# A change to a kernel

A Trainium2 kernel in raw Bass. Each change is traced through the code before it is run; then its result is given, and at the end why.

## The inputs

From the reference program:

~~~python
kernel_name = 'mk_gnn_resnorm_d4_gnn_r16_5ad15f'
~~~

The reference program's inputs, by name, type and shape:

~~~text
x: float32 [3125, 128]
src: int32 [103125]
dst: int32 [103125]
edge_weight: float32 [103125]
L0_gnn_Wq: float32 [128, 128]
L0_gnn_bq: float32 [128]
L0_gnn_Wk: float32 [128, 128]
L0_gnn_bk: float32 [128]
L0_gnn_Wv: float32 [128, 128]
L0_gnn_bv: float32 [128]
L0_gnn_Wo: float32 [128, 128]
L0_gnn_bo: float32 [128]
L0_gnn_ln1_g: float32 [128]
L0_gnn_ln1_b: float32 [128]
L0_gnn_W1: float32 [128, 512]
L0_gnn_b1: float32 [512]
L0_gnn_W2: float32 [512, 128]
L0_gnn_b2: float32 [128]
L0_gnn_ln2_g: float32 [128]
L0_gnn_ln2_b: float32 [128]
L1_gnn_W_self: float32 [2, 128, 128]
L1_gnn_b_self: float32 [2, 128]
L1_gnn_W_neigh: float32 [2, 128, 128]
L1_gnn_b_neigh: float32 [2, 128]
L1_gnn_layer_bias: float32 [2, 128]
L1_gnn_W_agg: float32 [128, 128]
L1_gnn_b_agg: float32 [128]
L2_gnn_W1l: float32 [128, 128]
L2_gnn_b1l: float32 [128]
L2_gnn_W1r: float32 [128, 128]
L2_gnn_b1r: float32 [128]
L2_gnn_a1: float32 [4, 32]
L2_gnn_c1: float32 [128]
L2_gnn_g1: float32 [128]
L2_gnn_be1: float32 [128]
L2_gnn_W2l: float32 [128, 128]
L2_gnn_b2l: float32 [128]
L2_gnn_W2r: float32 [128, 128]
L2_gnn_b2r: float32 [128]
L2_gnn_a2: float32 [4, 32]
L2_gnn_c2: float32 [128]
L2_gnn_g2: float32 [128]
L2_gnn_be2: float32 [128]
L2_gnn_W3l: float32 [128, 128]
L2_gnn_b3l: float32 [128]
L2_gnn_W3r: float32 [128, 128]
L2_gnn_b3r: float32 [128]
L2_gnn_a3: float32 [1, 128]
L2_gnn_c3: float32 [128]
L2_gnn_g3: float32 [128]
L2_gnn_be3: float32 [128]
L3_gnn_W: float32 [128, 128]
L3_gnn_b: float32 [128]
L3_gnn_gamma: float32 [128]
L3_gnn_beta: float32 [128]
~~~

## The kernel

This version passes the check below. Parts that the changes do not touch are left out, as marked.

~~~python
from contextlib import ExitStack
import concourse.bass as bass
import concourse.mybir as mybir
F32 = mybir.dt.float32
I32 = mybir.dt.int32
ALU = mybir.AluOpType
ACT = mybir.ActivationFunctionType
BF16 = mybir.dt.bfloat16
X_AXIS = mybir.AxisListType.X
P = 128
N_NODES = 3125
N_EDGES = 103125
D = 128
BLOCKS = -(-N_NODES // P)
GROUP = 4
# ... lines 16 to 29 left out
RING_STEPS = 32
# ... lines 31 to 72 left out
PORTIONS = STEPS // PORTION
PORTION_GROUPS = PORTION // GROUP
# ... lines 75 to 82 left out
RING_PORTIONS = 3
# ... lines 84 to 88 left out
        self.sem, self.base = sem, 0
    def at(self, n):
        return n + self.base
# ... lines 92 to 114 left out
        self.eng, self.count, self.n = eng, count, 0
# ... lines 116 to 126 left out
class Sweeps:
    def __init__(self, B, *stages, orders={}, beside=None):
        halves = HALVES if len(stages) > 1 else ((0, GROUPS),)
        turns = [(s, h) for s in range(len(stages)) for h in range(len(halves))]
        def order_of(which):
            return [(step, g) for s, h in orders.get(which, turns) for step in stages[s] if step[1] == which for g in range(*halves[h])]
# ... lines 133 to 181 left out
        (name, e, after, emit), g = self.ordered["tensor"][at]
# ... lines 183 to 187 left out
        for at in self.of_group[self.groups[-1]]:
            self.one(eng, at)
class Loads:
    def __init__(self, B, pairs):
        self.pairs, self.landed = pairs, B.count("load_beside")
    def issue(self, eng):
        for dst, src in self.pairs:
            eng.dma_start(dst, src, allow_slow_non_contiguous=True).then_inc(self.landed.sem, 16)
    def wait(self, eng):
        eng.wait_ge(self.landed.sem, self.landed.at(16 * len(self.pairs)))
    def done(self):
        self.landed.advance(16 * len(self.pairs))
# ... lines 200 to 212 left out
def transpose_steps(B, name, src, dst, after):
    def turn(eng, g):
# ... lines 215 to 220 left out
    return [(name + ".turn", "tensor", after, turn), (name, "scalar", [name + ".turn"], keep)]
# ... lines 222 to 235 left out
def add_step(name, dst, a, b, after, op=ALU.add):
# ... lines 237 to 254 left out
def layernorm_steps(B, name, dst, src, after, gamma=None, beta=None):
# ... lines 256 to 266 left out
        return eng.activation(grp(rs, g, GROUP), var, ACT.Sqrt, bias=B.eps[:, 0:1])
# ... lines 268 to 299 left out
def load(B, pairs):
    landed = B.count("load")
    with B.nc.Block() as block:
        @block.sync
        def _(eng):
            for dst, src in pairs:
                eng.dma_start(dst, src, allow_slow_non_contiguous=True).then_inc(landed.sem, 16)
            eng.wait_ge(landed.sem, landed.at(16 * len(pairs)))
    landed.advance(16 * len(pairs))
# ... lines 309 to 319 left out
class EdgeOrder:
    CHECKS = 3
    def __init__(self, B, ctx, tab, dst_f, step_f, ones):
# ... lines 323 to 331 left out
        self.before, self.after = B.sb(ctx, "before", [P, P]), B.sb(ctx, "after", [P, P])
# ... lines 333 to 339 left out
    def compare(self, eng):
# ... lines 341 to 343 left out
        eng.tensor_scalar(self.before[:, :], self.B.iota[:, :], self.step_f[:, 0:1], None, ALU.is_lt)
# ... lines 345 to 358 left out
def sort_edges_if_needed(B, order):
    nc = B.nc
    tab, keys, counters, placed = order.tab, order.keys, order.counters, order.placed
    flag, before, after, edge_p, zero = order.flag, order.before, order.after, order.edge_p, order.zero
    token, wait_holder = B.count("sort_token").sem, B.count("sort_wait_holder").sem
    moved_in = [B.count(f"sort_moved{j}").sem for j in range(5)]
    with ExitStack() as ctx:
# ... lines 366 to 386 left out
        count_steps = [
# ... lines 388 to 395 left out
            tt(part, same, before, ALU.mult), total_of(rank, part),
# ... lines 397 to 422 left out
        def program(which):
            def run(eng):
                unsorted = eng.value_load(flag[0:1, 0:1], min_val=0, max_val=1)
                with eng.If(unsorted):
                    if which == "vector":
                        eng.sem_inc(token, 1)
                    at = 1
                    for moved, (steps, turns) in zip(moved_in, phases):
                        per = sum(n for _, n, _ in steps)
                        moves_per = sum(16 for e, _, _ in steps if e == "gpsimd")
                        def turn(c):
                            done, m = at, 0
                            for e, n, emit in steps:
                                if e == which:
                                    eng.wait_ge(token, c * per + done)
                                if e == which == "gpsimd":
                                    eng.sem_inc(wait_holder, 1)
# ... lines 440 to 442 left out
                                    eng.sem_inc(token, 1)
# ... lines 444 to 446 left out
                        if turns == 1:
                            turn(0)
                        else:
                            with eng.Fori(0, turns) as c:
                                turn(c)
                        at += per * turns
# ... lines 453 to 459 left out
class FirstQueries:
    def __init__(self, B, parts_ctx, ctx):
# ... lines 462 to 468 left out
        before = "xt"
        for dst, c in ((q, "q"), (k_, "k"), (v_, "v")):
            steps.append(matmul_step(c + "mm", B, [(xt, wt["W" + c][:, :])], [before]))
            steps.append(add_row_step(c, dst, B.ps, wt["b" + c], ALU.add, [c + "mm"]))
            before = c
# ... lines 474 to 703 left out
        self.B, self.eng = B, eng
# ... lines 705 to 723 left out
        self.lo, self.at, self.w = (B.sb(ctx, n, [P, A_PAD]) for n in ("adj_lo", "adj_at", "adj_w"))
# ... lines 725 to 754 left out
        at, lo, dst = (B.sb(ctx, n, [P, A_COLS, P]) for n in ("a_at", "a_lo", "a_dst"))
# ... lines 756 to 886 left out
                    out=by_turn[:, :, 0], in0=part_int[:, 0:A_STEPS].rearrange("p (i s) -> p i s", s=A_TURN)[:, :, A_TURN - 1],
                    scalar=float(NEED_FIELD), in1=by_turn[:, :, 0], op0=ALU.mult, op1=ALU.add))
                link(eng.tensor_copy(A.evac_table[:, :], read[:, 0:n]))
                next_block = bounds[0:1, 0:BLOCKS * BLOCK_WINDOWS].rearrange("p (k j) -> p k j", j=BLOCK_WINDOWS)[:, 1:BLOCKS, 0]
                link(eng.tensor_scalar(part_int[:, 0:BLOCKS - 1], next_block, 1.0, None, ALU.add))
                link(eng.tensor_scalar(part_int[:, 0:BLOCKS - 1], part_int[:, 0:BLOCKS - 1], 1, None, ALU.arith_shift_right))
                link(eng.memset(A.end_table[:, :], n))
                link(eng.tensor_copy(A.end_table[:, 0:BLOCKS - 1], part_int[:, 0:BLOCKS - 1]))
                eng.wait_ge(picked[0].sem, picked[0].at(16 * A_COLS))
                eng.tensor_scalar(lo_i[:, :, :], rows["src"][:, :, :], P - 1, None, ALU.bitwise_and)
                link(eng.tensor_scalar(hi_i[:, :, :], rows["src"][:, :, :], 7, None, ALU.arith_shift_right))
                link(eng.tensor_copy(lo[:, :, :], lo_i[:, :, :]))
                assert link.n == turned_at, link.n
                eng.tensor_scalar(at[:, :, :], hi_i[:, :, :], float(WIN), None, ALU.mult)
                eng.wait_ge(picked[1].sem, picked[1].at(16 * A_COLS))
                link(eng.tensor_tensor(dst[:, :, :], rows["dst"][:, :, :], window[:, :].rearrange(
                    "p (c o) -> p c o", o=1).to_broadcast([P, A_COLS, P]), ALU.subtract))
                link(eng.tensor_scalar(dst[:, :, :], dst[:, :, :], -0.5, WIN - 0.5, ALU.max, ALU.min))
                link(eng.tensor_tensor(at[:, :, :], at[:, :, :], dst[:, :, :], ALU.add))
            @block.tensor
            def _(eng):
                eng.wait_ge(ve.sem, ve.at(1))
                for c in range(0, A_COLS, 4):
                    n = min(4, A_COLS - c)
                    ins = eng.matmul(B.ps[:, c * P:(c + n) * P], ones[:, :], diag[:, c:c + n, :], start=True, stop=True)
                ins.then_inc(pe.sem, 1)
                eng.wait_ge(ve.sem, ve.at(turned_at))
                for c in range(A_COLS):
                    ins = eng.transpose(B.ps[:, 2048 + c * P:2048 + (c + 1) * P], lo[:, c, :], B.ident[:, :])
                ins.then_inc(pe.sem, 1)
                eng.wait_ge(ve.sem, ve.at(turned_at + 3))
                for c in range(A_COLS):
                    ins = eng.transpose(B.ps[:, c * P:(c + 1) * P], at[:, c, :], B.ident[:, :])
                ins.then_inc(pe.sem, 1)
                eng.wait_ge(picked[2].sem, picked[2].at(16 * A_COLS))
                eng.wait_ge(act.sem, act.at(1))
                for c in range(A_COLS):
                    ins = eng.transpose(B.ps[:, 2048 + c * P:2048 + (c + 1) * P], rows["w"][:, c, :], B.ident[:, :])
                ins.then_inc(pe.sem, 1)
            @block.scalar
            def _(eng):
                for j, (t, base) in enumerate(((A.lo, 2048), (A.at, 0), (A.w, 2048))):
                    eng.wait_ge(pe.sem, pe.at(j + 2))
                    eng.activation(t[:, :], B.ps[:, base:base + A_PAD], ACT.Copy).then_inc(act.sem, 1)
        ve.advance(turned_at + 3)
        pe.advance(4)
        act.advance(3)
        for c in picked:
            c.advance(16 * A_COLS)
def dot_scores_and_adjacency(B, A, table, heads, query_parts, logits, loads):
    nc = B.nc
    width = 2 * D
    dim = D // heads
    LOCALS = 4
    with ExitStack() as ctx:
        rows = B.sb(ctx, "rows", [P, RING_STEPS * width])
        local = B.sb(ctx, "local_ring", [P, LOCALS, WIDE], BF16)
        off = B.sb(ctx, "off", [P, 2, WIDE], BF16)
        hot_t = B.sb(ctx, "hot_t", [P, 2, WIDE], BF16)
        z = B.sb(ctx, "z", [P, 2, WIDE])
        lo = B.sb(ctx, "lo_hot", [P, A_HOTS, A_GROUP, P])
        at = B.sb(ctx, "at_hot", [P, A_HOTS, A_GROUP, SPAN])
        stage = B.sb(ctx, "stage", [P, BLOCKS * A_LINE])
        landed = [B.count(f"gather{s}") for s in range(RING_STEPS)]
        kept = [B.count(f"kept{q}") for q in range(RING_GROUPS)]
        local_in = [B.count(f"local{q}") for q in range(LOCALS)]
        index, off_made, hot_made, asked, zed = (B.count(n) for n in ("index", "off", "hot", "asked", "zed"))
        hots, weighed, summed, copied, room, stored = (
            B.count("adj_" + n) for n in ("hots", "weighed", "summed", "copied", "room", "stored"))
        wait_holder = B.count("wait_holder")
        def group_rows(q, lo_col):
            return rows[:, q * GROUP * width:(q + 1) * GROUP * width].rearrange(
                "p (k w) -> p k w", w=width)[:, :, lo_col:lo_col + D]
        def steps_of(t, n, k):
            return t[:, bass.ds(n * A_GROUP + k, 2)].rearrange("p (k o) -> p k o", o=1)
        with nc.Block() as block:
            @block.gpsimd
            def _(eng):
                with eng.Fori(0, RING_TURNS) as i:
                    for h in range(RING_GROUPS // 2):
                        eng.wait_ge(index.sem, index.at(h + 1) + i * (RING_GROUPS // 2))
                        for q in range(2 * h, 2 * h + 2):
                            eng.wait_ge(kept[q].sem, kept[q].at(0) + i * 16)
                            if q >= 2:
                                before = landed[(q - 1) * GROUP - 1]
# ... lines 972 to 977 stand in the diff
                eng.sem_inc(room.sem, 2)
                loads.issue(eng)
                end = eng.alloc_register(f"end{B.fresh()}")
                lines = stage[:, :].rearrange("p (h l) -> p h l", l=A_LINE)
                with eng.Fori(0, BLOCKS) as b:
                    eng.load(end, A.end_table[0:1, bass.ds(b, 1)])
                    eng.wait_ge(copied.sem, eng.snap(end, min_val=1, max_val=A_STEPS // 2) + copied.at(A_SLOTS))
                    eng.dma_start(B.adj[bass.ds(b * P, P), :].rearrange("p (h d) -> p h d", d=P),
                                  lines[:, :, bass.ds((b % 2) * P, P)]).then_inc(stored.sem, 16)
                    eng.wait_ge(stored.sem, stored.at(16) + b * 16)
                    eng.sem_inc(room.sem, 1)
                eng.free_register(end)
                for q in range(RING_GROUPS):
                    eng.wait_ge(kept[q].sem, kept[q].at(16 * RING_TURNS))
                loads.wait(eng)
            @block.scalar
            def _(eng):
                def ask(n, q):
                    eng.activation(B.index_ring[:, q * GROUP:(q + 2) * GROUP],
                                   B.edge_src[:, bass.ds(n * GROUP, 2 * GROUP)], ACT.Copy).then_inc(index.sem, 1)
                def make_hot_t(n, slot, ring, landed_at):
                    eng.wait_ge(asked.sem, asked.at(1) + n)
                    eng.wait_ge(local_in[ring].sem, landed_at)
                    eng.activation(off[:, slot, :], local[:, ring, :], ACT.Square, bias=B.part[:, 1:2]).then_inc(off_made.sem, 1)
                    eng.wait_ge(off_made.sem, off_made.at(1) + n)
                    eng.activation(hot_t[:, slot, :], off[:, slot, :], ACT.Relu, bias=B.part[:, 2:3], scale=-1.0
                                   ).then_inc(hot_made.sem, 1)
                def fetch(n, slot):
                    eng.dma_start(local[:, slot, :], bass.AP(tensor=B.local_rows.tensor, offset=n * WIDE,
                                                             ap=[[0, P], [1, WIDE]])).then_inc(local_in[slot].sem, 16)
                def keep(n, q):
                    eng.dma_start(over_groups(B.spool[bass.ds(n * P, P), :]), group_rows(q, D)).then_inc(kept[q].sem, 16)
                pairs = RING_GROUPS // 2
                regs = [[eng.alloc_register(f"evac{B.fresh()}") for j in range(A_TURN // 4)] for h in range(pairs)]
                need = eng.alloc_register(f"need{B.fresh()}")
                for n in range(3):
                    fetch(n, n)
                for q in range(0, AHEAD, 2):
                    ask(q, q)
                make_hot_t(0, 0, 0, local_in[0].at(16))
                with eng.Fori(0, RING_TURNS) as i:
                    for q in range(RING_GROUPS):
                        n = i * RING_GROUPS + q
                        if q % 2 == 0:
                            pair = i * (RING_GROUPS // 2) + q // 2
                            eng.load(regs[q // 2], A.evac_table[0:1, bass.ds(pair * (A_TURN // 2), A_TURN // 2)].bitcast(I32))
                            twos = [eng.snap(r, donate=True, min_val=0, max_val=(1 << 31) - 1) for r in regs[q // 2]]
                            eng.reg_alu(need, twos[0] // NEED_FIELD, 31, ALU.bitwise_and)
                            eng.wait_ge(room.sem, eng.snap(need, min_val=0, max_val=BLOCKS - 1) + (room.at(0) + 1))
                            eng.wait_ge(zed.sem, zed.at((AHEAD + 2) * 2) + n * 2)
                            ask(n + AHEAD, (q + AHEAD) % RING_GROUPS)
                        eng.wait_ge(off_made.sem, off_made.at(1) + n)
                        fetch(n + 3, (q + 3) % LOCALS)
                        ring = (q + 1) % LOCALS
                        make_hot_t(n + 1, (q + 1) % 2, ring, local_in[ring].at(16 * ((q + 1) // LOCALS + 1))
                                   + i * (16 * RING_GROUPS // LOCALS))
                        for k in range(A_PAIRS):
                            j = (q % 2) * A_PAIRS + k
                            eng.wait_ge(summed.sem, summed.at(A_HOTS * A_PAIRS + k + 1) + n * A_PAIRS)
                            eng.wait_ge(copied.sem, copied.at(A_SLOTS + k - 1) + n * A_PAIRS)
                            write = field(twos[j // 2], 16 * (j % 2), READ_FIELD, A_LINE // (2 * WIN) - 1, 2 * WIN)
                            read = field(twos[j // 2], 16 * (j % 2) + READ_FIELD.bit_length() - 1, 8, A_SLOTS - 1, 512) + A_BANK * 512
                            eng.activation(stage[:, :].rearrange("p (h l) -> p h l", l=A_LINE)[:, :, bass.ds(write, 2 * WIN)]
                                           .rearrange("p h (w d) -> p h w d", d=WIN),
                                           B.ps[:, bass.ds(read, 512)].rearrange("p (w r) -> p w r", w=2)[:, :, 0:SPAN]
                                           .rearrange("p w (h d) -> p h w d", d=WIN), ACT.Copy).then_inc(copied.sem, 1)
                        for s in range(q * GROUP, (q + 1) * GROUP):
                            eng.wait_ge(landed[s].sem, landed[s].at(16) + i * 16)
                        keep(n, q)
                for r in sum(regs, []) + [need]:
                    eng.free_register(r)
            @block.vector
            def _(eng):
                eng.sem_inc(zed.sem, RING_GROUPS * 2)
                def make_adjacency_hots(n, slot):
                    eng.wait_ge(summed.sem, summed.at(A_PAIRS) + n * A_PAIRS)
                    for k in range(0, A_GROUP, 2):
                        ins = eng.tensor_tensor(at[:, slot, k:k + 2, :],
                                                A.iota[:, :].rearrange("p (o n) -> p o n", o=1).to_broadcast([P, 2, SPAN]),
                                                steps_of(A.at, n, k).to_broadcast([P, 2, SPAN]), ALU.is_equal)
# ... lines 1058 to 1064 left out
                with eng.Fori(0, RING_TURNS) as i:
                    for q in range(RING_GROUPS):
# ... lines 1067 to 1069 left out
                        for s in range(q * GROUP, (q + 1) * GROUP):
                            eng.wait_ge(landed[s].sem, landed[s].at(16) + i * 16)
# ... lines 1072 to 1078 left out
            def _(eng):
                eng.sem_inc(asked.sem, 2)
                eng.sem_inc(summed.sem, A_HOTS * A_PAIRS)
                eng.sem_inc(copied.sem, A_SLOTS)
# ... lines 1083 to 1121 left out
        for c in landed:
# ... lines 1123 to 1212 left out
class BesideFirstPass:
# ... lines 1214 to 1216 left out
    def __init__(self, B, ctx, gat, turned, biases):
# ... lines 1218 to 1221 left out
        self.ve, self.pe, self.dma, self.stored, self.turn, self.copied, self.summed = (
            B.count("portion_" + n) for n in ("ve", "pe", "dma", "stored", "turn", "copied", "summed"))
# ... lines 1224 to 1238 left out
    def tensor(self, eng, n):
        B = self.B
        if n == self.TURN_AFTER:
            for j in range(4):
                ins = eng.transpose(self.bank(j * D, D), self.turned[j][1], B.ident[:, :])
            ins.then_inc(self.turn.sem, 1)
        if n == self.LAST_TURN_AFTER:
            eng.wait_ge(self.copied.sem, self.copied.at(4))
            eng.transpose(self.bank(0, D), self.turned[4][1], B.ident[:, :]).then_inc(self.turn.sem, 1)
# ... lines 1248 to 1253 left out
    def scalar(self, eng):
# ... lines 1255 to 1259 left out
        for j, (dst, _) in enumerate(self.turned):
            eng.wait_ge(self.turn.sem, self.turn.at(1 + j // 4))
# ... lines 1262 to 1342 left out
    def done(self):
# ... lines 1344 to 1347 left out
        self.turn.advance(2)
        self.copied.advance(5)
        self.summed.advance(4)
        self.loads.done()
def gat_pass(B, table, heads, att, xt, xl, own, w_r, b_r, make_end):
    nc = B.nc
    dim = D // heads
    R = heads * PORTION
    SUM_BANKS, ASK_BANK, TURN_BANK = 4, 4, 6
    HOTS, MIXES = 4, 4
    OPS, TURNED, KEPT, SCORED = 24, 6, 5, 2 * PORTION_GROUPS + 1
    BEHIND = PORTION_GROUPS + PORTION_GROUPS // 2
    ASKED_FOR = STEP_GROUPS + 3
    with ExitStack() as ctx:
        rows = B.sb(ctx, "rows", [P, RING_PORTIONS, PORTION_GROUPS, GROUP * LINE])
        index = B.sb(ctx, "index", [P, RING_PORTIONS, PORTION], I32)
        local = B.sb(ctx, "local_ring", [P, LOCALS, WIDE], BF16)
        hot_t = B.sb(ctx, "hot_t", [P, HOTS, WIDE])
        z = B.sb(ctx, "z", [P, 2, WIDE])
        lg = B.sb(ctx, "logits", [P, RING_PORTIONS, P])
        hot = B.sb(ctx, "vhot", [P, MIXES, WIDE])
        mix = B.sb(ctx, "mix", [P, MIXES, WIDE])
        mask = B.sb(ctx, "mask", [P, RING_PORTIONS, MASK_WIDE])
        row_mask = B.sb(ctx, "row_mask", [1, RING_PORTIONS, ROW_WIDE])
        queries = B.sb(ctx, "xr", [P, GROUPS * WIDE])
        lt, top, ex, total, run = (B.sb(ctx, n, [P, P]) for n in ("lt", "top", "ex", "total", "run"))
        scans = B.sb(ctx, "scans", [P, 2 * P])
        alpha = B.sb(ctx, "alpha", [P, R])
        carry = B.sb(ctx, "carry", [P, 3])
        scale = B.sb(ctx, "scale", [P, heads])
        kept_max = B.sb(ctx, "kept_max", [P, RING_PORTIONS, PORTION, 2, 4])
        row_f, row_b, row_s, open_f, open_b, open_s = (
            B.sb(ctx, n, [1, heads, OPEN]) for n in ("row_f", "row_b", "row_s", "open_f", "open_b", "open_s"))
        carry_row = B.sb(ctx, "carry_row", [1, 3, P])
        sum_before, factor, newest = (B.sb(ctx, n, [1, heads]) for n in ("sum_before", "factor", "newest"))
        ones = B.sb(ctx, "row_ones", [1, P])
        landed = [B.count(f"gather{g}") for g in range(RING_PORTIONS * PORTION_GROUPS)]
        local_in = [B.count(f"local{r}") for r in range(LOCALS)]
        masks_in = [B.count(f"masks{h}") for h in range(RING_PORTIONS)]
        asked_index, hot_made, asked, zed, reduced = (
            B.count("gat_" + n) for n in ("index", "hot", "asked", "zed", "reduced"))
        soft, turned, kept, stored = (B.count("gat_" + n) for n in ("soft", "turned", "kept", "stored"))
        hot_v, mixed, used, moved, blank = (B.count("gat_" + n) for n in ("hot_v", "mixed", "used", "moved", "blank"))
        wait_holder = B.count("wait_holder")
        picked = [B.count(f"gat_picked{half}") for half in range(2)]
        end = make_end(z[:, :, :].rearrange("p s w -> p (s w)"), hot)
        targets, of_nodes = (B.count("gat_" + n) for n in ("targets", "of_nodes"))
        NODE_OPS = 5
        def node_op(g, k):
            return g * NODE_OPS + k
        def run_portions(eng, emit):
            with eng.Fori(0, 1):
                emit(0, 0, 0, True, False)
            with eng.Fori(0, 1):
                emit(1, 1, 0, True, True)
            with eng.Fori(0, PORTIONS // RING_PORTIONS) as i:
                emit(i * RING_PORTIONS + 2, 2, i, True, True)
                emit(i * RING_PORTIONS + 3, 0, i + 1, True, True)
                emit(i * RING_PORTIONS + 4, 1, i + 1, True, True)
            emit(PORTIONS, 2, PORTIONS // RING_PORTIONS, False, True)
            emit(PORTIONS + 1, 0, PORTIONS // RING_PORTIONS + 1, False, False)
        def summed(p, q, ahead):
            if not isinstance(p, int):
                return True
            return 0 <= p * PORTION_GROUPS + q + ahead - BEHIND < STEP_GROUPS
        def turned_in(k):
            return B.bank(TURN_BANK + k % 2)
        def bank_after(four, shift, banks):
            return ((four // (1 << (shift + 2)) + banks) % SUM_BANKS).with_bounds(min_val=0, max_val=SUM_BANKS - 1) * 512
        def in_portion(t, q):
            return t.rearrange("p (h s) -> p s h", h=heads)[:, q * GROUP:(q + 1) * GROUP, :]
        def by_head(row):
            return row.rearrange("p (h s) -> p h s", h=heads)
        def mask_of(slot, at, n):
            return mask[0:R, slot, at:at + n]
        def row_of(slot, at, n):
            return row_mask[:, slot, at:at + n].rearrange("p (o s) -> p o s", o=1).to_broadcast([1, heads, n])
        def scan_row(slot, at):
            return row_mask[:, slot, at:at + heads * OPEN]
        def flat(t):
            return t[:, :, :].rearrange("p h s -> p (h s)")
        with nc.Block() as block:
            @block.gpsimd
            def _(eng):
                def wait_landed(p, slot, turn, q, gathers):
                    if q >= 0:
                        group, turns = landed[slot * PORTION_GROUPS + q], turn
                    elif isinstance(p, int) and p == 0:
                        return
                    else:
                        group, turns = landed[(slot - 1) % RING_PORTIONS * PORTION_GROUPS + PORTION_GROUPS + q], turn - (slot == 0)
                    eng.wait_ge(group.sem, group.at(16 * gathers) + turns * (16 * GROUP))
                    eng.sem_inc(wait_holder.sem, 1)
                def portion(p, slot, turn, scored, weighed):
                    if not scored:
                        return
                    eng.wait_ge(asked_index.sem, asked_index.at(1) + p)
                    for q in range(PORTION_GROUPS):
                        eng.wait_ge(mixed.sem, mixed.at(1 + q) + p * PORTION_GROUPS)
                        if q < 2 and isinstance(p, int) and p == 0:
                            eng.sem_inc(wait_holder.sem, 1)
                        for k in range(GROUP):
# ... lines 1450 to 1455 stand in the diff
                run_portions(eng, portion)
                eng.wait_ge(stored.sem, stored.at(16 * (RING_PORTIONS + PORTIONS)))
                for b in range(BLOCKS):
                    eng.indirect_dma_start(B.got[:, b, :, :].rearrange("p j h -> p (j h)"), None, B.maxima,
                                           bass.IndirectOffsetOnAxis(ap=B.node_at[:, b:b + 1], axis=0)).then_inc(picked[b >= HALVES[1][0] * GROUP].sem, 16)
            @block.sync
            def _(eng):
                eng.sem_inc(stored.sem, 16 * RING_PORTIONS)
                def fetch(n, ring):
                    if not (isinstance(n, int) and n < LOCALS):
                        eng.wait_ge(hot_made.sem, hot_made.at(1 - LOCALS) + n)
                    eng.dma_start(local[:, ring, :], bass.AP(tensor=B.local_rows.tensor, offset=n * WIDE,
                                                             ap=[[0, P], [1, WIDE]])).then_inc(local_in[ring].sem, 16)
                def fetch_masks(p, slot):
                    if not isinstance(p, int):
                        eng.wait_ge(soft.sem, soft.at(-OPS) + p * OPS)
                    for h in range(heads):
                        eng.dma_start(mask[h * PORTION:(h + 1) * PORTION, slot, :],
                                      B.masks[bass.ds(p * PORTION, PORTION), :]).then_inc(masks_in[slot].sem, 16)
                    eng.dma_start(row_mask[:, slot, :], B.row_masks[bass.ds(p, 1), :]).then_inc(masks_in[slot].sem, 16)
                def store_maxima(j, of):
                    eng.wait_ge(kept.sem, kept.at(KEPT) + j * KEPT)
                    eng.dma_start(B.maxima.rearrange("(l s) c -> l s c", s=STEPS)[:, bass.ds(j * PORTION, PORTION), :],
                                  kept_max[:, of, :, :, :].rearrange("p s j h -> p s (j h)")).then_inc(stored.sem, 16)
                def portion(p, slot, turn, scored, weighed):
                    if scored:
                        for q in range(PORTION_GROUPS):
                            fetch(p * PORTION_GROUPS + q, q % LOCALS)
                            if q == 2 and not (isinstance(p, int) and p < 2):
                                store_maxima(p - 2, (slot - 2) % RING_PORTIONS)
                            if q == 4:
                                fetch_masks(p, slot)
                    elif weighed:
                        for n in range(STEP_GROUPS, ASKED_FOR):
                            fetch(n, n % LOCALS)
                        for j in (p - 2, p - 1):
                            store_maxima(j, j % RING_PORTIONS)
                run_portions(eng, portion)
                eng.wait_ge(stored.sem, stored.at(16 * (RING_PORTIONS + PORTIONS)))
                end.sync(eng)
            @block.scalar
            def _(eng):
                def ask(p, slot):
                    eng.activation(index[:, slot, :], B.edge_src[:, bass.ds(p * PORTION, PORTION)], ACT.Copy).then_inc(asked_index.sem, 1)
                def make_hot(v, m):
                    eng.wait_ge(used.sem, used.at(1) + m)
                    for k in range(GROUP):
                        ins = eng.activation(hot[:, v % MIXES, k * P:(k + 1) * P], B.iota[:, :], ACT.Square, scale=-1.0,
                                             bias=B.edge_local[:, bass.ds(m * GROUP + k, 1)])
                    ins.then_inc(hot_v.sem, 1)
                    eng.wait_ge(hot_v.sem, hot_v.at(1) + m * 2)
                    eng.activation(hot[:, v % MIXES, :], hot[:, v % MIXES, :], ACT.Relu, bias=B.part[:, 2:3], scale=-4.0).then_inc(hot_v.sem, 1)
                def move(m, q, regs):
                    four = regs.load(q, 1, m)[0]
                    eng.wait_ge(used.sem, used.at(MIXES + 1) + m)
                    eng.wait_ge(moved.sem, moved.at(2) + m)
                    eng.activation(B.sums[:, bass.ds(field(four, 26, 8, GROUPS - 1, 512), 512)],
                                   B.ps[:, bass.ds(bank_after(four, 24, SUM_BANKS - 1), 512)], ACT.Copy).then_inc(moved.sem, 1)
                def portion(p, slot, turn, scored, weighed):
                    for q in range(PORTION_GROUPS):
                        n = p * PORTION_GROUPS + q
                        if summed(p, q, -1):
                            move(n - 1 - BEHIND, q, moved_blocks[slot])
                        if scored and q == 0:
                            eng.wait_ge(zed.sem, zed.at(1) + n)
                            ask(p + 2, (slot + 2) % RING_PORTIONS)
                        if weighed and q == 0:
                            bank = turned_in(0)
                            eng.wait_ge(turned.sem, turned.at(1 - TURNED) + p * TURNED)
                            eng.activation(lt[0:R, :], bank[0:R, 0:P], ACT.Copy).then_inc(kept.sem, 1)
                        if weighed and q == 3:
                            bank = turned_in(3)
                            eng.wait_ge(turned.sem, turned.at(4 - TURNED) + p * TURNED)
                            eng.wait_ge(mixed.sem, mixed.at(RING_PORTIONS * PORTION_GROUPS - PORTION_GROUPS) + p * PORTION_GROUPS)
                            eng.activation(row_s[:, :, 1:OPEN], by_head(bank[0:1, P:P + R]), ACT.Copy)
                            eng.activation(alpha[:, :], bank[:, 0:R], ACT.Copy).then_inc(kept.sem, 1)
                        if weighed and q == 5:
                            bank = turned_in(5)
                            eng.wait_ge(stored.sem, stored.at(0) + p * 16)
                            eng.wait_ge(turned.sem, turned.at(6 - TURNED) + p * TURNED)
# ... lines 1536 to 1556 left out
            def _(eng):
# ... lines 1558 to 1569 left out
                eng.sem_inc(soft.sem, OPS)
                eng.sem_inc(zed.sem, 1)
                eng.sem_inc(mixed.sem, RING_PORTIONS * PORTION_GROUPS)
# ... lines 1573 to 1575 left out
                def portion(p, slot, turn, scored, weighed):
# ... lines 1577 to 1586 left out
                    def scan_maxima():
                        kept_at(1)
                        eng.wait_ge(masks_in[other].sem, masks_in[other].at(16 * (heads + 1))
                                    + (turn if slot else turn - 1) * (16 * (heads + 1)))
# ... lines 1591 to 1655 left out
                    for q in range(PORTION_GROUPS):
                        n = p * PORTION_GROUPS + q
                        zz = z[:, q % 2, :]
                        if scored:
                            here = landed[slot * PORTION_GROUPS + q]
                            eng.wait_ge(asked.sem, asked.at(3) + n)
                            eng.wait_ge(here.sem, here.at(16 * GROUP) + turn * (16 * GROUP))
# ... lines 1663 to 1719 left out
            def _(eng):
                eng.sem_inc(asked.sem, 2)
                eng.sem_inc(used.sem, MIXES)
                eng.sem_inc(moved.sem, 2)
# ... lines 1724 to 1742 left out
                def portion(p, slot, turn, scored, weighed):
# ... lines 1744 to 1788 left out
                    turns = (turn_logits, turn_ends, turn_carry, turn_weights, turn_sums, turn_totals)
                    clear = (None, None if isinstance(p, int) and p == 1 else lambda: eng.wait_ge(kept.sem, kept.at(-KEPT) + p * KEPT),
# ... lines 1791 to 1799 left out
                    for q in range(PORTION_GROUPS):
# ... lines 1801 to 1803 left out
                        if weighed and q < len(turns):
                            if clear[q]:
                                clear[q]()
                            turns[q]()
# ... lines 1808 to 1823 left out
        for t in range(RING_PORTIONS):
            turns = len(range(t, PORTIONS, RING_PORTIONS))
            masks_in[t].advance(16 * (heads + 1) * turns)
            for q in range(PORTION_GROUPS):
                landed[t * PORTION_GROUPS + q].advance(16 * GROUP * turns)
# ... lines 1829 to 1893 left out
class NextTable:
# ... lines 1895 to 1941 left out
        eng.activation(grp(self.h, g), self.B.bank(g), ACT.Relu, scale=self.wt["g_col"][:, 0:1], bias=self.wt["be_col"][:, 0:1]
                       ).then_inc(self.kept.sem, 1)
# ... lines 1944 to 2048 left out
    def tensor(self, eng):
        B, h = self.B, self.h
        def turn(g):
# ... lines 2052 to 2062 left out
        for g in range(GROUPS):
            turn(g)
# ... lines 2065 to 2227 left out
def value_pass(B, heads, extra, extra_width):
    nc = B.nc
    dim = D // heads
    with ExitStack() as ctx:
# ... lines 2232 to 2245 left out
        with nc.Block() as block:
# ... lines 2247 to 2277 left out
            def _(eng):
                eng.memset(B.extra_sums[:, :, :], 1.0)
                eng.memset(parts[:, :, :, :], 0.0).then_inc(blank.sem, 1)
                eng.sem_inc(mixed.sem, BODY_GROUPS)
# ... lines 2282 to 2294 left out
            def _(eng):
                eng.sem_inc(used.sem, BODY_GROUPS)
# ... lines 2297 to 2345 left out
def attention_layer(B, queries, parts_ctx, allocate):
# ... lines 2347 to 2349 left out
    with ExitStack() as ctx:
# ... lines 2351 to 2396 left out
        before = "ht"
        for c in range(hidden):
            inner += [(f"ff{c}", "tensor", [before], hidden_mm(c)),
                      (f"relu{c}", "scalar", [f"ff{c}"], hidden_relu(c))]
            before = f"relu{c}"
        inner += [matmul_step("ff", B, [(h1[c], w2[:, c, :]) for c in range(hidden)], [before])]
# ... lines 2403 to 2627 left out
~~~

## The check

Each version is built for the chip and then run in the instruction-level simulator with its race detector on. The run must end, and the outputs must be finite and agree with the reference within bounds. A version can fail by a data race, a semaphore race, a deadlock, NaN or inf, wrong values, a read of memory that it has not written, or a refusal by the build. The simulator fills memory that was never written with NaN and refuses most reads of bytes that still belong to an earlier tile.

## Change 1, to the kernel above

~~~diff
--- before.py
+++ after.py
@@ -972,6 +972,10 @@
                                 eng.wait_ge(before.sem, before.at(16) + i * 16)
                             eng.sem_inc(wait_holder.sem, 1)
                             for s in range(q * GROUP, (q + 1) * GROUP):
+                                if q and s == q * GROUP + GROUP // 2:
+                                    before = landed[s - GROUP - 1]
+                                    eng.wait_ge(before.sem, before.at(16) + i * 16)
+                                    eng.sem_inc(wait_holder.sem, 1)
                                 gather_rows(B, eng, rows, table, width, s, landed)
             @block.sync
             def _(eng):
@@ -1450,6 +1454,8 @@
                             s = q * GROUP + k
                             if k == 0:
                                 wait_landed(p, slot, turn, q - 2, GROUP)
+                            if k == GROUP // 2:
+                                wait_landed(p, slot, turn, q - 1, GROUP // 2)
                             eng.indirect_dma_start(rows[:, slot, q, k * LINE:(k + 1) * LINE], None, table,
                                                    bass.IndirectOffsetOnAxis(ap=index[:, slot, s:s + 1], axis=0)
                                                    ).then_inc(landed[slot * PORTION_GROUPS + q].sem, 16)
~~~

### Trace

1. The hunks, in order.
   - Hunk 1 (`dot_scores_and_adjacency`, gpsimd): for `q >= 1`, before the third gather of a group, it adds a wait on `landed[s - GROUP - 1]` and an increment of `wait_holder`.
   - Hunk 2 (`gat_pass`, gpsimd): at `k == GROUP // 2` it adds `wait_landed(p, slot, turn, q - 1, GROUP // 2)`. This touches a `landed` group semaphore and `wait_holder`.
   - No buffer, shape or PSUM bank changes.

2. Hunk 1, indices. `GROUP = 4`.
   - For q=1, s=6: `landed[1]`.
   - For q=2, s=10: `landed[5]`.
   - For q=7, the last of `RING_STEPS = 32`, s=30: `landed[25]`.
   - Each is the second gather of group q-1, issued earlier in the same trip. q=0 is skipped, so no negative index occurs.

3. Hunk 1, values. Here `landed = [B.count(f"gather{s}") for s in range(RING_STEPS)]` gives one semaphore per step. The consumer line `eng.wait_ge(landed[s].sem, landed[s].at(16) + i * 16)` expects 16 per trip.
   - On trip 0 the new wait asks for 16; on trip i it asks for 16 + 16i.
   - The only gather in flight on that semaphore is the one asked for. The next one on it is issued a trip later on this same engine, after this wait.
   - Could another DMA fill the count? No: the semaphore is private to the step.
   - Could it block? The gather is already issued and needs nothing further from gpsimd. Closed.

4. `wait_holder` gains more increments in both places. Could they meet a wait wrongly? No printed line waits on `wait_holder` in either pass. Whether a left-out line advances or reads it cannot be seen.

5. Hunk 2, which group.
   - p=0, q=0: q-1 = -1, and `elif isinstance(p, int) and p == 0: return` leaves at once.
   - p=0, q=1: `landed[0]`, turn 0, threshold 16*2 = 32.
   - p=1, slot 1, q=0: the slot-0 group at `PORTION_GROUPS - 1`, turn 0, threshold 32.
   - p=3, slot 0, turn 1 (first trip, i=0), q=0: slot 2, `turns = turn - (slot == 0)` = 0, threshold 32. That group was gathered at p=2, turn 0.
   - A middle trip, i=5, slot 2, q=3: `landed[2 * PORTION_GROUPS + 2]`, threshold 32 + 5*64 = 352.
   - Last portions: `scored` False returns before any wait.
   - Every group named has been issued, so no deadlock arises.

6. Hunk 2, what can meet the count. The increment is `.then_inc(landed[slot * PORTION_GROUPS + q].sem, 16)`, made by all four gathers k=0..3 of a group.
   - When gpsimd reaches k=2 of group q, the loop over group q-1 has issued all four of its gathers. Together they bring 64, and the wait asks for 32.
   - Was an earlier wait placed between those four? At k=2 of group q-1 the wait is on group q-2, and at k=0 of group q it is also on q-2. Neither orders the four gathers of q-1 among themselves.
   - So up to four increments of 16 are outstanding against a threshold of 32. Gathers 0 and 1 can meet it, but so can 2 and 3, or parts of all four.

7. Does queue order on gpsimd make it gathers 0 and 1? The Trainium skill, on DMA, says descriptors of one queue start in order but that nothing orders completion across the 16 engines. It also says that with two DMAs in flight on one semaphore, an intermediate count can be filled by the later one. The count of 32 therefore names no particular pair of gathers.

8. How the other uses of these semaphores differ.
   - The unchanged `wait_landed(p, slot, turn, q - 2, GROUP)` asks for 64 + turns*64, all that is issued, so only one set of increments meets it.
   - The vector wait `here.at(16 * GROUP)` is likewise the full count.
   - Step 3's wait is on a private semaphore. Only the new half count in `gat_pass` is partial.
   - One unchanged count is less strict: scalar's `stored.at(0) + p * 16` may stand while several maxima stores are out. The printed lines do not close that, so some doubt remains about how strictly same-queue completions are judged.

9. Do wrong data follow? No reader takes rows on the half count. Slot reuse is guarded by `mixed`, and vector still waits for the full 64. The half wait only throttles issue, so values stay right and no data race is added.

10. Weighing. Hunk 1 is sound, and hunk 2's indices, turns and liveness are sound. The fault is the half count: 32 of 64 on a semaphore shared by four gathers in flight, met from p=0, q=1 onward on every schedule. The forecast is a semaphore race reported in `gat_pass`. The alternative is a pass, if completions on the one gpsimd queue are taken as ordered.

Verdict before the run: it fails with a semaphore race (chance of passing: 40 in 100).

### Result

The version failed with a semaphore race.

~~~text
SemaphoreRace: Pool (I-8881) waits for semaphore $139 s_gather0 >= 448, which can be met by Pool (I-8862) (incremented it to 432), Pool (I-8865) (incremented it to 448) and also by Pool (I-8868) (incremented it to 464), Pool (I-8871) (incremented it to 480): on hardware the wait may pass after either.
~~~

## Trying a fix

Steps 6 and 7 found it: the wait of Pool (I-8881) on s_gather0 for 448 (base 416, plus 32) counts 432 and 448 while 464 and 480 are also outstanding. Asking for the group's full count leaves no uncounted increment in flight.

~~~diff
--- before.py
+++ after.py
@@ -1456,5 +1456,5 @@
                                 wait_landed(p, slot, turn, q - 2, GROUP)
                             if k == GROUP // 2:
-                                wait_landed(p, slot, turn, q - 1, GROUP // 2)
+                                wait_landed(p, slot, turn, q - 1, GROUP)
                             eng.indirect_dma_start(rows[:, slot, q, k * LINE:(k + 1) * LINE], None, table,
                                                    bass.IndirectOffsetOnAxis(ap=index[:, slot, s:s + 1], axis=0)
~~~

The wait now counts all four gathers of group q-1; the next increment on that semaphore is issued a turn later, behind the wait. All four are issued before it, so it cannot deadlock, and at most six gathers stay in flight. Hunk 1 waits on per-step semaphores and needs no mending. What remains is a second race hidden later in the run or a left-out use of `wait_holder`; both seem unlikely. Chance of passing: 88 in 100.

The patched version passed the check.

The run confirms that the full count removes the reported race and shows no other; the patched version was not run on a chip. The patch cures the fault but gives up an overlap: gathers 2 and 3 of group q-1 must now land too. The wait at `k == 0` merely repeats an earlier one. A semaphore per half would keep the overlap. "base 416" is a reading that assumes turn 0; the message does not show it.

## Why change 1 failed

The deciding rule is in the Trainium skill on DMA: with several DMAs in flight on one semaphore, an intermediate count names none of them. With those DMAs in flight, an increment that the wait does not count is safe only when it is ordered after the wait or after the increments counted, and the last two gathers of a group are ordered after neither.

Before the change, `wait_landed(p, slot, turn, q - 2, GROUP)` always asked for the full count.

On a chip the wait may indeed pass early, but the printed vector wait still asks for `here.at(16 * GROUP)`. The wait on q - 2 also keeps at most eight gathers outstanding, as before. So likely only the checker objects; not run.

The trace in hindsight. Step 6 decided it, step 7 supplied the rule, and step 10 named the place. The thresholds in step 5 are relative to the semaphore's base, which is 416 if the reported wait is one of turn 0.

The result settles the doubt in steps 8 and 10 for these gathers: the checker does not take their completions on the one Pool queue as ordered. The patched version leaves the `stored.at(0) + p * 16` wait of step 8 unchanged and passes, so the check does not object to it; why is not shown. Step 4 and the `mixed` guard in step 9 rest partly on left-out lines.

To carry over. When a change adds a wait on a semaphore that several DMAs share, compare its threshold with the total of every increment that may have arrived by then, from any engine. With those DMAs in flight, a smaller count is safe only where each increment left out is ordered after the wait or after the increments counted; issue from one queue does not by itself give that order.
